# A change to a kernel

A Trainium2 kernel in raw Bass. Each change is traced through the code before it is run; then its result is given, and at the end why.

## The inputs

The reference program's inputs, by name, type and shape:

~~~text
x: float32 [2, 512, 128]
ctx_768: float32 [2, 154, 96]
L0_xattn_Wq: float32 [128, 128]
L0_xattn_bq: float32 [128]
L0_xattn_Wk: float32 [96, 128]
L0_xattn_bk: float32 [128]
L0_xattn_Wv: float32 [96, 128]
L0_xattn_bv: float32 [128]
L0_xattn_Wo: float32 [128, 128]
L0_xattn_bo: float32 [128]
L0_ffn_w_gate: int32 [384, 128]
L0_ffn_w_up: int32 [384, 128]
L0_ffn_w_down: int32 [128, 384]
L1_xattn_W_d2v: float32 [128, 96]
L1_xattn_b_d2v: float32 [128]
L1_xattn_W_img: float32 [128, 128]
L1_xattn_b_img: float32 [128]
L1_xattn_W_txt: float32 [128, 128]
L1_xattn_b_txt: float32 [128]
L1_xattn_W_att0: float32 [64, 128]
L1_xattn_b_att0: float32 [64]
L1_xattn_W_att1: float32 [64, 128]
L1_xattn_b_att1: float32 [64]
L1_xattn_W_f1: float32 [512, 256]
L1_xattn_b_f1: float32 [512]
L1_xattn_W_f2: float32 [128, 512]
L1_xattn_b_f2: float32 [128]
L1_ffn_sim_matrix: float32 [128, 16]
L1_ffn_gates: float32 [16]
L1_ffn_q_proj: float32 [16, 128, 128]
L1_ffn_k_proj: float32 [16, 128, 128]
L1_ffn_v_proj: float32 [16, 128, 128]
L1_ffn_o_proj: float32 [16, 128, 128]
~~~

## The kernel

This version passes the check below. Parts that the changes do not touch are left out, as marked.

~~~python
from contextlib import ExitStack
import concourse.bass as bass
from concourse import mybir
F32 = mybir.dt.float32
BF16 = mybir.dt.bfloat16
F32R = mybir.dt.float32r
I32 = mybir.dt.int32
ALU = mybir.AluOpType
ACT = mybir.ActivationFunctionType
AX = mybir.AxisListType
EPS_LN = 1e-5
CLAMP = 10000.0
MAGIC = 12582912.0
NEG = -1.0e30
R = 128
def build(nc, x, ctx_kv, Wq, bq, Wk, bk, Wv, bv, Wo, bo, w_gate, w_up, w_down,
          W_d2v, b_d2v, W_img, b_img, W_txt, b_txt, W_att0, b_att0, W_att1, b_att1,
          W_f1, b_f1, W_f2, b_f2, sim_matrix, gates, q_proj, k_proj, v_proj, o_proj, out):
    B, T, C = x.shape
    NK, CK = ctx_kv.shape[1:]
    NT = B * T // R
    TB = T // R
    H = 16
    D = C // H
    HG = 4
    NG = H // HG
    NX = 3
    NS = 4
    KM = R
    KT = NK - KM
    KP = 32
    KW = KM + KP
    HC = w_gate.shape[0] // R
    FC = W_f1.shape[0] // R
    E = sim_matrix.shape[1]
    HA = W_att0.shape[0]
    NC = B * NK
    SC0 = float(D) ** -0.5
    SC1 = float(C) ** -0.5
    with ExitStack() as stack:
        def sb(name, shape, dt=F32):
            return stack.enter_context(nc.sbuf_tensor(name, shape, dt))
# ... lines 43 to 48 stand in the diff
                sems[name] = stack.enter_context(nc.semaphore(name))
            return sems[name]
        def low_ready(m):
            if m < 2 * E:
# ... lines 53 to 55 left out
            return S("xlo"), 2 * E + (m - 2 * E) // 2 + 1
        PS = stack.enter_context(nc.psum_tensor("PS", [R, 8, 512], F32))
        def bank(k, n=512, off=0, rows=R):
            return PS[0:rows, k, off:off + n]
# ... lines 60 to 66 stand in the diff
        X = sb("X", [R, NT, C])
        XN = sb("XN", [R, NT, C])
        XNT = sb("XNT", [R, NT * R])
        XB = sb("XB", [R, NT, C])
# ... lines 71 to 74 left out
        SEL = sb("SEL", [96, E, R], BF16)
        WE = sb("WE", [R, E, 3, C])
        OE = sb("OE", [R, E, C])
        SIM = sb("SIM", [R, E])
        SIM2 = sb("SIM2", [R, E])
        simr = sb("simr", [R, E])
# ... lines 81 to 96 left out
        ctxT = eb("ctxT", [CK, B, NK])
        ctxTail = eb("ctxTail", [CK, B, HG, KP])
        Wq_s = eb("Wq_s", [R, C])
        Wk_s = eb("Wk_s", [CK, C])
        Wv_s = eb("Wv_s", [CK, C])
        Wo_s = eb("Wo_s", [R, C])
# ... lines 103 to 120 stand in the diff
        SG = eb("SG", [R, 2, T])
        HH = eb("HH", [R, HC, T])
        WL = [eb("WL0", [R, CK]), eb("WL1", [R, C]), eb("WL2", [R, C]), eb("WL3", [R, C]), eb("WL4", [R, C]),
              eb("WL5", [R, FC * 2 * C]), eb("WL6", [R, FC * R])]
        WQb = [eb(f"WQb{j}", list(WL[j].shape), BF16) for j in range(7)]
        WLt = eb("WLt", [R, FC * 2 * C], BF16)
        WQT = [eb("WQT0", [CK, R], BF16), eb("WQT1", [R, R], BF16), eb("WQT2", [R, R], BF16), eb("WQT3", [R, R], BF16),
               eb("WQT4", [R, R], BF16), eb("WQT5", [R, FC * 2, R], BF16), eb("WQT6", [R, FC, R], BF16)]
        wsum = eb("wsum", [R, 7])
        wsc = eb("wsc", [R, 7])
        wth = eb("wth", [R, 2, 7])
        amax = eb("amax", [R, 6])
# ... lines 133 to 140 left out
        IMG = eb("IMG", [R, NC])
        QI = eb("QI", [R, NC], BF16)
        KA = [eb(f"KA{l}", [R, B, NK]) for l in range(2)]
        KKm = [eb(f"KKm{l}", [R, B, R]) for l in range(2)]
        KKt = [eb(f"KKt{l}", [KT, B, R]) for l in range(2)]
        avg = eb("avg", [R, B])
        avga = eb("avga", [R, 2])
# ... lines 148 to 164 stand in the diff
        WEl = sb("WEl", [R, E, 3, C], F32R)
        OEh = sb("OEh", [R, E, C], F32R)
        OEl = sb("OEl", [R, E, C], F32R)
        XE = sb("XE", [R, NX, T])
        XEh = sb("XEh", [R, NX, T], F32R)
        XEl = sb("XEl", [R, NX, T], F32R)
        RWS = sb("RWS", [R, NT, 96], BF16)
# ... lines 172 to 175 left out
        AOT = sb("AOT", [R, NT * R])
# ... lines 177 to 187 left out
        def _(sp):
            for b in range(B):
                sp.dma_start(X[:, b * TB:(b + 1) * TB, :], x[b].rearrange("(i p) c -> p i c", p=R)).then_inc(S("ld_x"), 16)
            sp.dma_start(CM[:, :, :], ctx_kv[:, 0:KM, :].rearrange("b p c -> p b c")).then_inc(S("ld_ctx"), 16)
            sp.dma_start(CT[:, :, :], ctx_kv[:, KM:NK, :].rearrange("b p c -> p b c")).then_inc(S("ld_ctx"), 16)
# ... lines 193 to 195 left out
            for k, v in enumerate((bq, bk)):
                sp.dma_start(cols[:, k:k + 1], v.rearrange("(p o) -> p o", o=1)).then_inc(S("ld_attn"), 16)
            sp.dma_start(rows_b[:, 0, :], bv.rearrange("(o c) -> o c", o=1).to_broadcast([R, C])).then_inc(S("ld_attn"), 16)
            sp.dma_start(Wo_s[:, :], Wo).then_inc(S("ld_wo"), 16)
            sp.dma_start(rows_b[:, 1, :], bo.rearrange("(o c) -> o c", o=1).to_broadcast([R, C])).then_inc(S("ld_wo"), 16)
# ... lines 201 to 207 left out
                sp.dma_start(OE[:, s:s + 4, :], o_proj[s:s + 4].rearrange("e c h -> c e h")).then_inc(S("ld_oe"), 16)
            for b in range(B):
                sp.wait_ge(S("out_ready"), b + 1)
                sp.dma_start(out[b].rearrange("(i p) c -> p i c", p=R), X[:, b * TB:(b + 1) * TB, :]).then_inc(S("st_out"), 16)
# ... lines 212 to 270 stand in the diff
            ln_rstd(4)
            for b in range(B):
                sl = slice(b * TB, (b + 1) * TB)
                rsqrt(rn[:, sl], ssq[:, sl], vare[:, sl], 1e-12, S("ssq"), S("rn"), TB * (b + 1), R)
            def low_part(m):
# ... lines 276 to 278 left out
                pool.tensor_tensor(XEl[:, m % NX, :], XE[:, m % NX, :], XEh[:, m % NX, :].bitcast(F32), ALU.subtract).then_inc(S("xlo_gpsimd"), 1)
            for e in range(E):
                pool.wait_ge(S("w_hi"), e + 1)
                pool.tensor_tensor(WEl[:, e, :, :], WE[:, e, :, :], WEh[:, e, :, :].bitcast(F32), ALU.subtract).then_inc(S("w_lo"), 1)
            for e in range(0, E, 4):
                pool.wait_ge(S("o_hi"), e // 4 + 1)
                pool.tensor_tensor(OEl[:, e:e + 4, :], OE[:, e:e + 4, :], OEh[:, e:e + 4, :].bitcast(F32), ALU.subtract).then_inc(S("o_lo"), 1)
# ... lines 286 to 288 left out
        def _(act):
            for j, w in enumerate((W_d2v, W_img, W_txt, W_att0, W_att1)):
                act.dma_start(WL[j][0:w.shape[0], :], w).then_inc(S("ld_wl"), 16)
            act.dma_start(WL[5][:, :].rearrange("p (k c) -> p k c", k=FC), W_f1.rearrange("(k p) c -> p k c", p=R)).then_inc(S("ld_wl"), 16)
            act.dma_start(WL[6][:, :], W_f2).then_inc(S("ld_wl"), 16)
            for k, v in enumerate((b_d2v, b_img, b_txt)):
                act.dma_start(cols[:, 2 + k:3 + k], v.rearrange("(p o) -> p o", o=1)).then_inc(S("ld_bl"), 16)
            for k, v in enumerate((b_att0, b_att1)):
                for d in range(2):
                    act.dma_start(cols[d * HA:(d + 1) * HA, 5 + k:6 + k], v.rearrange("(p o) -> p o", o=1)).then_inc(S("ld_bl"), 16)
            with nc.allow_non_contiguous_dma(reason="a bias of 512 values, one per partition and chunk"):
                act.dma_start(bfc[:, :], b_f1.rearrange("(k p) -> p k", p=R)).then_inc(S("ld_bl"), 16)
# ... lines 301 to 306 stand in the diff
                if n < NT * NG:
                    act.wait_ge(S("shifted"), n + 1)
                    if n >= 2:
                        act.wait_ge(S("probs_turned"), n - 1)
# ... lines 311 to 316 stand in the diff
                    if m >= 2:
                        act.wait_ge(S("pv"), m - 1)
                    act.activation(PT0[:, m % 2, :], PS[:, 4:6, :].rearrange("p a b -> p (a b)")[:, 0:(HG + 1) * R],
                                   ACT.Copy).then_inc(S("probsT"), 1)
# ... lines 321 to 325 left out
            for l in range(2):
# ... lines 327 to 329 left out
                for i in range(NT):
                    act.activation(P1[:, i, :], PS[:, i // 2, (i % 2) * NK:(i % 2 + 1) * NK], ACT.Exp, bias=nm1[:, i:i + 1],
                                   scale=SC1, accum_out=den1[:, i:i + 1]).then_inc(S("p1"), 1)
                act.wait_ge(S("p1_turned"), 2 * (l + 1))
                for b in range(B):
                    act.activation(PX1[:, b * T:(b + 1) * T], bank(6 + b, rows=KT), ACT.Copy).then_inc(S("p1_tail"), 1)
            act.wait_ge(S("f1b"), 1)
            for n in range(B * FC):
                b, k = divmod(n, FC)
                act.wait_ge(S("h_sum"), n + 1)
                act.activation(HT[:, k, b * T:(b + 1) * T], bank(n % 4), ACT.Relu, bias=f1b[:, k, b:b + 1],
                               scale=osc[:, 5:6]).then_inc(S("h"), 1)
            act.wait_ge(S("sc"), 6)
            for k in range(FC):
                act.activation(HT[:, k, :], HT[:, k, :], ACT.Copy, scale=rinv[:, 5:6], bias=MAGIC).then_inc(S("h_rnd"), 1)
# ... lines 345 to 351 left out
            def high_part(m):
# ... lines 353 to 355 left out
                act.activation(XEh[:, m % NX, :], XE[:, m % NX, :], ACT.Copy).then_inc(S("xhi"), 1)
            def weight_high(e):
                act.activation(WEh[:, e, :, :], WE[:, e, :, :], ACT.Copy).then_inc(S("w_hi"), 1)
            def causal_scalar(b, t):
                k0 = 3 * b
                if 1 <= t < TB + 1:
# ... lines 362 to 366 left out
                    act.activation(PCT[:, n % 2, 0:(q + 1) * R], bank(k0 + 1, (q + 1) * R), ACT.Copy).then_inc(S("pcT"), 1)
                if t < TB:
# ... lines 369 to 372 left out
                    act.activation(PC[:, n % 2, 0:(t + 1) * R], bank(k0, (t + 1) * R), ACT.Exp, bias=cnm[:, n:n + 1],
                                   scale=SC1, accum_out=cden[:, n:n + 1]).then_inc(S("pc"), 1)
                if t == 0:
                    act.wait_ge(S("v_turned"), b + 1)
                    act.activation(VV[:, b * TB:(b + 1) * TB, :].rearrange("p i c -> p (i c)"), bank(k0 + 2), ACT.Copy).then_inc(S("vv"), 1)
# ... lines 378 to 383 left out
            for m in range(4 * E):
# ... lines 385 to 389 left out
                if ph == 1 and e % 4 == 0:
                    act.activation(OEh[:, e:e + 4, :], OE[:, e:e + 4, :], ACT.Copy).then_inc(S("o_hi"), 1)
                if ph in (1, 2) and e == 0:
                    b = ph - 1
                    act.wait_ge(S("expert"), m)
                    act.activation(qkT[:, 0, b * T:(b + 1) * T], bank(3 * b), ACT.Copy).then_inc(S("qkv_out"), 1)
                    if b:
                        act.wait_ge(S("v_turned"), b)
                    act.activation(VC[:, :], bank(3 * b + 2), ACT.Copy).then_inc(S("qkv_out"), 1)
                if ph in (1, 2) and 1 <= e <= TB + 4:
                    causal_scalar(ph - 1, e - 1)
                if ph == 3 and e == 0:
                    act.wait_ge(S("expert"), m)
                    act.activation(OC[:, :], bank(0), ACT.Copy).then_inc(S("oc"), 1)
            act.wait_ge(S("expert"), 4 * E)
            act.wait_ge(S("oc_turned"), 1)
            act.activation(OC[:, :], bank(1), ACT.Copy).then_inc(S("oc"), 1)
        @block.tensor
        def _(pe):
            def turn(dst, src, n=R, idn=ident):
                return pe.transpose(dst, src, idn[0:n, 0:n])
            def ln_turn(stage, banks):
                for b in range(B):
                    for i in range(TB):
                        t = b * TB + i
# ... lines 415 to 421 stand in the diff
                last = turn(bank(0, KT, b * NK + KM, CK), CT[:, b, :], KT)
            last.then_inc(S("ctxT_ps"), 1)
            ln_turn(1, [1, 2])
            pe.wait_ge(S("ld_attn"), 16 * 6)
            pe.wait_ge(S("ctxT"), 3)
            pe.matmul(bank(3, NC), Wk_s[:, :], ctxT[:, :, :].rearrange("p b k -> p (b k)"), start=True, stop=True).then_inc(S("k_ps"), 1)
            for b in range(B):
                pe.matmul(bank(4, C, b * C), ctxT[:, b, 0:KM], Wv_s[:, :], start=True, stop=True)
                last = pe.matmul(bank(5, C, b * C), ctxTail[:, b, :, :].rearrange("p j k -> p (j k)"), Wv_s[:, :], start=True, stop=True)
            last.then_inc(S("v_ps"), 1)
# ... lines 432 to 453 stand in the diff
                if n >= 1:
                    pe.wait_ge(S("probsT"), n)
                for j in range(HG):
                    turn(bank(4, R, j * R), P0[:, n % 2, j * KM:(j + 1) * KM])
                turn(bank(5, R), P0[:, n % 2, HG * KM:]).then_inc(S("probs_turned"), 1)
            def pv(n):
                i, g = divmod(n, NG)
# ... lines 461 to 465 left out
                pe.matmul(bank(6, HG * w, g * HG * w), PT0[:, n % 2, HG * R:], VT[:, b, g, :, :].rearrange("p j d -> p (j d)"),
                          start=True, stop=False, skip_group_check=True)
                for j in range(HG):
                    last = pe.matmul(bank(6, w, (g * HG + j) * w), PT0[:, n % 2, j * R:(j + 1) * R], VM[:, b, g * HG + j, :],
                                     start=False, stop=j == HG - 1, skip_group_check=True)
                last.then_inc(S("pv"), 1)
            def turn_heads(i):
# ... lines 473 to 478 stand in the diff
                pe.matmul(bank(7, C, R), OT[:, :], Wo_s[:, :], start=True, stop=True).then_inc(S("attn"), 1)
# ... lines 480 to 485 stand in the diff
                    pv(n - 4)
                if n >= 9 and (n - 9) % NG == 0 and (n - 9) // NG < NT:
                    turn_heads((n - 9) // NG)
                if n >= 11 and (n - 11) % NG == 0:
                    project((n - 11) // NG)
# ... lines 491 to 506 left out
            def column_turn(k):
                pe.wait_ge(S("amax"), k + 1)
                pe.transpose(bank(6, R, 0, 1), amax[:, k:k + 1], ident[:, :]).then_inc(S("mxT"), 1)
            def spread(k):
                pe.wait_ge(S("mxr"), k + 1)
                pe.matmul(bank(6, 1), ones[0:1, :], grow[0:1, k:k + 1], start=True, stop=True).then_inc(S("mxb"), 1)
# ... lines 513 to 515 left out
            def context_step(t):
# ... lines 517 to 520 left out
                if t == 2:
                    pe.wait_ge(S("qx0"), 1)
                    pe.matmul(bank(7, NC), WQT[0][:, :], QC[:, :], start=True, stop=True).then_inc(S("bn0"), 1)
                if t == 5:
                    pe.wait_ge(S("qx1"), 1)
                    pe.matmul(bank(7, NC), WQT[1][:, :], QV[:, :], start=True, stop=True).then_inc(S("bn1"), 1)
                if t == 8:
                    pe.wait_ge(S("qx2"), 1)
                    for l in range(2):
                        pe.matmul(bank(7 - l, NC), WQT[3 + l][:, :], QI[:, :], start=True, stop=True).then_inc(S("bn_kv"), 1)
                if t == 9:
                    pe.wait_ge(S("ka"), 2)
                    for l in range(2):
                        for b in range(B):
                            turn(bank(6, R, (2 * l + b) * R), KA[l][:, b, 0:KM])
# ... lines 536 to 542 stand in the diff
                    if t == 0:
                        if b:
                            pe.wait_ge(S("ln2_XT"), b)
                        for i in range(TB):
# ... lines 547 to 570 left out
            for b in range(B):
# ... lines 572 to 574 left out
                pe.matmul(bank(b), WQT[2][:, :], QX[:, b * T:(b + 1) * T], start=True, stop=True).then_inc(S("bn_txt"), 1)
            for l in range(2):
# ... lines 577 to 587 left out
                for b in range(B):
# ... lines 589 to 591 left out
                    pe.matmul(bank(b), KKt[l][:, b, :], PX1[:, b * T:(b + 1) * T], start=False, stop=True).then_inc(S("upd"), 1)
# ... lines 593 to 597 left out
            for n in range(B * FC):
# ... lines 599 to 602 left out
                pe.matmul(bank(n % 4), WQT[5][:, 2 * k, :], QX[:, b * T:(b + 1) * T], start=True, stop=True).then_inc(S("h_sum"), 1)
            spread_max(5)
            pe.wait_ge(S("qh"), FC)
# ... lines 606 to 616 left out
            def weights_row(m):
# ... lines 618 to 620 left out
                pe.matmul(bank(6 + m % 2), SEL[:, e, :], RWT[:, b * T:(b + 1) * T], start=True, stop=True).then_inc(S("wrow"), 1)
# ... lines 622 to 679 left out
                        last = turn(bank(k0 + 1, R, i * R), AO[:, b * TB + i, :])
                    last.then_inc(S("aoT_ps"), 1)
            pe.wait_ge(S("rw_parts"), 1)
            for i in range(NT):
# ... lines 684 to 690 stand in the diff
                ph, e = divmod(m, E)
                if m + 3 < 4 * E:
                    weights_row(m + 3)
                expert(m)
# ... lines 695 to 700 left out
        def _(v):
            chain = [0]
            def link(ins):
                chain[0] += 1
                ins.then_inc(S("v_chain"), 1)
                v.wait_ge(S("v_chain"), chain[0])
# ... lines 707 to 717 left out
            def ln_out(stage, b, k):
                v.wait_ge(S(f"ln{stage}_T"), b + 1)
                v.tensor_copy(XNT[:, b * T:(b + 1) * T], bank(k)).then_inc(S(f"ln{stage}_XT"), 1)
# ... lines 721 to 736 left out
            for b in range(B):
                v.tensor_copy(ctxTail[:, b, :, 0:KT], cps[:, b, KM:NK].unsqueeze(1).to_broadcast([CK, HG, KT])).then_inc(S("ctxT"), 1)
            for b in range(B):
                for i in range(b * TB, (b + 1) * TB):
                    ln_norm(1, i)
            for b in range(B):
# ... lines 743 to 753 stand in the diff
                v.tensor_tensor(VM[:, b, :, 0:D], bank(4, C, b * C).rearrange("p (h d) -> p h d", h=H), bvr, ALU.add)
                for j in range(HG):
                    q = slice(j * KP, (j + 1) * KP)
                    src = bank(5, C, b * C).rearrange("p (g j d) -> p g j d", g=NG, j=HG)
# ... lines 758 to 786 stand in the diff
                    v.wait_ge(S("probs"), n - NS + 1)
                src = PS[:, 2 * (n % 2):2 * (n % 2) + 2, 0:2 * NK]
                v.tensor_scalar(SCL[:, n % NS, :, :].rearrange("p (a h) k -> p a (h k)", a=2), src, CLAMP, -CLAMP, ALU.min, ALU.max)\
                    .then_inc(S("clipped"), 1)
            def row_max(n):
                v.wait_ge(S("clipped"), n + 1)
                v.tensor_reduce(mx[:, n % NS, :], SCL[:, n % NS, :, :], AX.X, ALU.max).then_inc(S("rowmax"), 1)
            def normalise(i):
                v.wait_ge(S("pv"), NG * (i + 1))
# ... lines 796 to 799 left out
                v.tensor_tensor(ON[:, :, :], o[:, :, 0:D], rec0[:, :].unsqueeze(2).to_broadcast([R, H, D]), ALU.mult).then_inc(S("on"), 1)
            def take_heads(i):
                v.wait_ge(S("oT_ps"), i + 1)
                v.tensor_copy(OT[:, :], bank(7, R)).then_inc(S("oT"), 1)
            def add_residual(i):
                v.wait_ge(S("attn"), i + 1)
                v.tensor_tensor(X[:, i, :], bank(7, C, R), XB[:, i, :], ALU.add).then_inc(S("x1"), 1)
                v.wait_ge(S("x1"), i + 1)
                ln_stats(2, i)
            def ternary(j):
                rws = HA if j in (3, 4) else R
                w = WL[j].shape[1]
                link(v.tensor_scalar(WLt[0:rws, 0:w], WL[j][0:rws, :], wth[0:rws, 1, j:j + 1], None, ALU.is_lt))
                v.scalar_tensor_tensor(WQb[j][0:rws, :], WL[j][0:rws, :], wth[0:rws, 0, j:j + 1], WLt[0:rws, 0:w],
                                       ALU.is_gt, ALU.subtract).then_inc(S("wter"), 1)
                v.wait_ge(S("wter"), j + 1)
            for n in range(NT * NG + 8):
                if n >= 8 and (n - 8) % NG == 0 and (n - 8) // NG < NT:
                    normalise((n - 8) // NG)
                if n < NT * NG:
                    clip(n)
                if 1 <= n <= NT * NG:
                    row_max(n - 1)
                if n >= 10 and (n - 10) % NG == 0 and (n - 10) // NG < NT:
# ... lines 824 to 831 stand in the diff
                ln_norm(2, i)
            v.wait_ge(S("ld_ffn"), 48)
            v.tensor_scalar(WGf[:, :, :, :].rearrange("p a k c -> p (a k c)"), WGi[:, :, :, :].rearrange("p a k c -> p (a k c)"),
                            1.0 / 127.0, None, ALU.mult).then_inc(S("wg_f"), 1)
# ... lines 836 to 849 left out
            v.tensor_copy(WQT[5][:, :, :].rearrange("p k c -> p (k c)"), bview(6, FC * 2 * R, 0)).then_inc(S("wterT"), 1)
            v.tensor_copy(WQT[6][:, :, :].rearrange("p k c -> p (k c)"), bview(7, FC * R, 0)).then_inc(S("wterT"), 1)
# ... lines 852 to 854 left out
            def largest(k):
                v.wait_ge(S("mxT"), k + 1)
                v.tensor_reduce(grow[0:1, k:k + 1], bank(6, R, 0, 1), AX.X, ALU.max).then_inc(S("mxr"), 1)
            def step_size(k):
                v.wait_ge(S("mxb"), k + 1)
                link(v.tensor_scalar(isc[:, k:k + 1], bank(6, 1), 1e-8, 1.0 / 127.0, ALU.max, ALU.mult))
                v.reciprocal(rinv[:, k:k + 1], isc[:, k:k + 1]).then_inc(S("sc"), 1)
                v.wait_ge(S("sc"), k + 1)
# ... lines 863 to 870 stand in the diff
                if t in (0, 3, 6):
                    largest(t // 3)
                if t == 1:
                    step_size(0)
                    quantise(QC[:, :], cT, rounded[0:CK, 0:NC], 0, S("qx0"))
                    link(v.tensor_tensor(osc[:, 0:1], isc[:, 0:1], wsc[:, 0:1], ALU.mult))
                if t == 2:
                    v.wait_ge(S("bn0"), 1)
                    link(v.tensor_scalar(VIS[:, :], bank(7, NC), osc[:, 0:1], cols[:, 2:3], ALU.mult, ALU.add))
                    v.tensor_reduce(amax[:, 1:2], VIS[:, :], AX.X, ALU.max, apply_absolute_value=True).then_inc(S("amax"), 1)
# ... lines 881 to 884 left out
                if t == 5:
                    v.wait_ge(S("bn1"), 1)
                    link(v.tensor_scalar(IMG[:, :], bank(7, NC), osc[:, 1:2], cols[:, 3:4], ALU.mult, ALU.add))
                    v.tensor_reduce(amax[:, 2:3], IMG[:, :], AX.X, ALU.max, apply_absolute_value=True).then_inc(S("amax"), 1)
# ... lines 889 to 895 left out
                if t == 8:
                    for l in range(2):
                        v.wait_ge(S("bn_kv"), l + 1)
                        v.tensor_scalar(KA[l][:, :, :].rearrange("p b k -> p (b k)"), bank(7 - l, NC), osc[:, 3 + l:4 + l],
                                        cols[:, 5 + l:6 + l], ALU.mult, ALU.add).then_inc(S("ka"), 1)
# ... lines 901 to 905 left out
            for b in range(B):
                for t in range(HC + 2):
                    if t == 0:
                        v.wait_ge(S("ln2_T"), b + 1)
                        v.tensor_copy(XNT[:, b * T:(b + 1) * T], bank(4)).then_inc(S("ln2_XT"), 1)
                    elif t <= HC:
# ... lines 912 to 916 left out
                        v.tensor_tensor(HH[:, k, :], SG[:, n % 2, :], bank(2 * (n % 2) + 1), ALU.mult).then_inc(S("hid"), 1)
                    else:
                        v.wait_ge(S("ffn"), b + 1)
                        xb = X[:, b * TB:(b + 1) * TB, :].rearrange("p i c -> p (i c)")
                        v.tensor_tensor(xb, xb, bank(5), ALU.add).then_inc(S("x2"), 1)
# ... lines 922 to 925 left out
            for i in range(NT):
                ln_norm(3, i)
            v.wait_ge(S("ln3_xn"), NT)
# ... lines 929 to 935 stand in the diff
            v.wait_ge(S("ln3_XT"), 2)
            for b in range(B):
                sl = slice(b * T, (b + 1) * T)
                quantise(QX[:, sl], XNT[:, sl], RND[:, sl], 3, S("qx3"))
            for b in range(B):
                v.wait_ge(S("bn_txt"), b + 1)
                v.tensor_scalar(FT[:, b * T:(b + 1) * T], bank(b), osc[:, 2:3], cols[:, 4:5], ALU.mult, ALU.add).then_inc(S("fused"), 1)
            for l in range(2):
                v.wait_ge(S("s1"), l + 1)
                link(v.tensor_reduce(mx1[:, :], PS[:, 0:4, 0:2 * NK].rearrange("p a (i k) -> p a i k", i=2), AX.X, ALU.max))
                v.tensor_scalar(nm1[:, :], mx1[:, :], -SC1, None, ALU.mult).then_inc(S("nm1"), 1)
                for i in range(NT):
                    v.wait_ge(S("p1"), l * NT + i + 1)
                    link(v.reciprocal(rd1[:, i:i + 1], den1[:, i:i + 1]))
                    v.tensor_scalar(P1[:, i, :], P1[:, i, :], rd1[:, i:i + 1], 0.1, ALU.mult, ALU.mult).then_inc(S("p1n"), 1)
                for b in range(B):
                    v.wait_ge(S("p1_turned"), 2 * l + b + 1)
                    v.tensor_copy(PM1[:, b * T:(b + 1) * T], bank(4 + b)).then_inc(S("p1_main"), 1)
                for b in range(B):
                    v.wait_ge(S("upd"), 2 * l + b + 1)
                    ft = FT[:, b * T:(b + 1) * T]
                    v.tensor_tensor(ft, ft, bank(b), ALU.add).then_inc(S("fused"), 1)
# ... lines 958 to 960 left out
            v.tensor_reduce(amax[:, 4:5], avga[:, :], AX.X, ALU.max).then_inc(S("amax"), 1)
# ... lines 962 to 965 left out
            for b in range(B):
                sl = slice(b * T, (b + 1) * T)
                quantise(QX[:, sl], FT[:, sl], RND[:, sl], 4, S("qx4"))
            v.wait_ge(S("bn_avg"), 1)
            for k in range(FC):
                last = v.tensor_scalar(f1b[:, k, :], bank(5, B, k * B), osc[:, 5:6], bfc[:, k:k + 1], ALU.mult, ALU.add)
            last.then_inc(S("f1b"), 1)
            v.wait_ge(S("h"), B * FC)
            v.tensor_reduce(amax[:, 5:6], HT[:, :, :].rearrange("p k t -> p (k t)"), AX.X, ALU.max).then_inc(S("amax"), 1)
            largest(5)
            step_size(5)
            link(v.tensor_tensor(osc[:, 6:7], isc[:, 5:6], wsc[:, 6:7], ALU.mult))
# ... lines 978 to 984 stand in the diff
                link(v.scalar_tensor_tensor(X[:, sl, :].rearrange("p i c -> p (i c)"), bank(b), osc[:, 6:7],
                                            XB[:, sl, :].rearrange("p i c -> p (i c)"), ALU.mult, ALU.add))
                for i in range(b * TB, (b + 1) * TB):
# ... lines 988 to 1018 left out
            v.tensor_tensor(g2[:, :, :], g2[:, :, :], wide(r1[:, :]), ALU.subtract).then_inc(S("gshift"), 1)
# ... lines 1020 to 1023 left out
            v.tensor_tensor(RW[:, :, :], g3[:, :, :], wide(r1[:, :]), ALU.mult).then_inc(S("rw"), 1)
            v.wait_ge(S("rw"), 1)
            rws = [RWS[:, :, 32 * k:32 * k + E] for k in range(3)]
# ... lines 1027 to 1030 left out
            v.tensor_tensor(rws[2], g1[:, :, :], rws[1], ALU.subtract).then_inc(S("rw_parts"), 1)
            v.wait_ge(S("rwT_ps"), 1)
            v.tensor_copy(RWT[:, :], bank(6).bitcast(BF16)[0:96, :]).then_inc(S("rwT"), 1)
            def weigh(m):
                ph = m // E
                b = ph % 2
                src = XNT if ph < 2 else AOT
# ... lines 1038 to 1042 left out
                v.tensor_tensor(XE[:, m % NX, :], src[:, b * T:(b + 1) * T], bank(6 + m % 2), ALU.mult).then_inc(S("xe"), 1)
            def low_part(m):
# ... lines 1045 to 1049 left out
                v.tensor_tensor(XEl[:, m % NX, :], XE[:, m % NX, :], XEh[:, m % NX, :].bitcast(F32), ALU.subtract).then_inc(S("xlo"), 1)
# ... lines 1051 to 1067 left out
            def add_out(b):
                v.wait_ge(S("oc_turned"), b + 1)
                xb = X[:, b * TB:(b + 1) * TB, :].rearrange("p i c -> p (i c)")
# ... lines 1071 to 1094 left out
def kernel(**inputs):
# ... lines 1096 to 1105 left out
    shape = tuple(inputs['x'].shape)
# ... lines 1107 to 1110 left out
~~~

## The check

Each version is built for the chip and then run in the instruction-level simulator with its race detector on. The run must end, and the outputs must be finite and agree with the reference within bounds. A version can fail by a data race, a semaphore race, a deadlock, NaN or inf, wrong values, a read of memory that it has not written, or a refusal by the build. The simulator fills memory that was never written with NaN and refuses most reads of bytes that still belong to an earlier tile. The race detector takes semaphore waits and drains, with what follows from them, as order. Queue order serves between TensorE's matmuls and transposes, except in the row-tile case below; on another engine it does not order a compute instruction's write after an earlier compute instruction's read, whatever the distance. It also counts as data races, when nothing orders them, two engines on one PSUM bank and 32-partition quadrant, reads included; two matmuls from different row tiles of one tiling mode into one bank and quadrant; and two Pool instructions in which different Q7 cores both read or both write the same 16 partitions, the cores being counted from each operand's start partition. A wait on an engine's compute instruction covers its earlier compute instructions. Most reads of SBUF or PSUM bytes last written under another tensor's name are refused, padding included.

## Change 1, to the kernel above

~~~diff
--- before.py
+++ after.py
@@ -43,6 +43,9 @@
         early = ExitStack()
         def eb(name, shape, dt=F32):
             return early.enter_context(nc.sbuf_tensor(name, shape, dt))
+        attn_only = ExitStack()
+        def ab(name, shape, dt=F32):
+            return attn_only.enter_context(nc.sbuf_tensor(name, shape, dt))
         sems = {}
         def S(name):
             if name not in sems:
@@ -60,7 +63,7 @@
         ident = sb("ident", [R, R])
         identb = sb("identb", [R, R], BF16)
         ones = sb("ones", [R, R])
-        headmask = sb("headmask", [R, H])
+        headmask = sb("headmask", [R, HG])
         causal = sb("causal", [R, R])
         down16 = sb("down16", [R, E])
         half = sb("half", [R, NT])
@@ -103,18 +106,6 @@
         cols = eb("cols", [R, 8])
         bfc = eb("bfc", [R, FC])
         rows_b = eb("rows_b", [R, 3, C])
-        QT = eb("QT", [R, NT * R])
-        KTs = eb("KTs", [R, B, NK])
-        KBD = eb("KBD", [R, B, H, NK])
-        VM = eb("VM", [R, B, H, D + 1])
-        VT = eb("VT", [R, B, NG, HG, D + 1])
-        SCL = eb("SCL", [R, NS, HG, NK])
-        mx = eb("mx", [R, NS, HG])
-        P0 = eb("P0", [R, 2, HG * KW])
-        PT0 = eb("PT0", [R, 2, (HG + 1) * R])
-        rec0 = eb("rec0", [R, H])
-        ON = eb("ON", [R, H, D])
-        OT = eb("OT", [R, R])
         WGi = eb("WGi", [R, 3, HC, C], I32)
         WGf = eb("WGf", [R, 3, HC, C])
         WGT = eb("WGT", [R, 3, HC, R])
@@ -148,17 +139,37 @@
         avgr = eb("avgr", [R, B])
         QA = eb("QA", [R, B], BF16)
         f1b = eb("f1b", [R, FC, B])
+        QT = ab("QT", [R, NT * R])
+        QTh = ab("QTh", [R, NT * R], F32R)
+        QTl = ab("QTl", [R, NT * R], F32R)
+        QS = ab("QS", [R, NG, NT * R], F32R)
+        KTs = ab("KTs", [R, B, NK])
+        KTh = ab("KTh", [R, B, NK], F32R)
+        KTl = ab("KTl", [R, B, NK], F32R)
+        KS = ab("KS", [R, NG, B, NK], F32R)
+        KBD = ab("KBD", [R, B, NG, HG, NK], F32R)
+        STACK = ab("STACK", [R, NG, 10, KP], F32R)
+        VM = ab("VM", [R, B, H, D + 1])
+        VT = ab("VT", [R, B, NG, HG, D + 1])
+        SCL = ab("SCL", [R, NS, HG, NK])
+        mx = ab("mx", [R, NS, HG])
+        P0 = ab("P0", [R, 2, HG * KW])
+        PT0 = ab("PT0", [R, 2, (HG + 1) * R])
+        rec0 = ab("rec0", [R, H])
+        ON = ab("ON", [R, H, D])
+        OT = ab("OT", [R, R])
+        attn_only.close()
         FT = eb("FT", [R, NT * R])
         RND = eb("RND", [R, NT * R])
         QX = eb("QX", [R, NT * R], BF16)
         QH = eb("QH", [R, FC, NT * R], BF16)
-        HT = KBD[:, :, :, :].rearrange("p b h k -> p (b h k)")[:, 0:FC * NT * R].rearrange("p (k t) -> p k t", k=FC)
+        HT = eb("HT", [R, FC, NT * R])
         mx1 = eb("mx1", [R, NT])
         nm1 = eb("nm1", [R, NT])
         den1 = eb("den1", [R, NT])
         rd1 = eb("rd1", [R, NT])
-        P1 = SCL[:, 0:NT // HG, :, :].rearrange("p a h k -> p (a h) k")
-        PM1 = QT
+        P1 = eb("P1", [R, NT, NK])
+        PM1 = eb("PM1", [R, NT * R])
         PX1 = eb("PX1", [KT, NT * R])
         early.close()
         WEh = sb("WEh", [R, E, 3, C], F32R)
@@ -212,59 +223,66 @@
             sp.wait_ge(S("st_out"), 16 * B)
         @block.gpsimd
         def _(pool):
-            pool.memset(ident[:, :], 0.0).then_inc(S("c0"), 1)
-            pool.memset(ones[:, :], 1.0).then_inc(S("c0"), 1)
-            pool.memset(headmask[:, :], 1.0).then_inc(S("c0"), 1)
-            pool.memset(causal[:, :], 0.0).then_inc(S("c0"), 1)
-            pool.memset(half[:, :], -0.5).then_inc(S("c0"), 1)
-            pool.wait_ge(S("c0"), 5)
-            pool.affine_select(out=ident[:, :], in_=ident[:, :], compare_op=ALU.not_equal, fill=1.0, base=0,
-                               pattern=[[-1, R]], channel_multiplier=1).then_inc(S("c1"), 1)
-            pool.affine_select(out=headmask[:, :], in_=headmask[:, :], compare_op=ALU.is_ge, fill=0.0, base=0,
-                               pattern=[[-D, H]], channel_multiplier=1).then_inc(S("c1"), 1)
-            pool.wait_ge(S("c1"), 2)
-            pool.affine_select(out=headmask[:, :], in_=headmask[:, :], compare_op=ALU.is_ge, fill=0.0, base=D - 1,
-                               pattern=[[D, H]], channel_multiplier=-1).then_inc(S("consts"), 1)
+            chain = [0]
+            def link(ins):
+                chain[0] += 1
+                ins.then_inc(S("p_chain"), 1)
+                pool.wait_ge(S("p_chain"), chain[0])
+            pool.memset(ident[:, :], 0.0).then_inc(S("p_chain"), 1)
+            pool.memset(ones[:, :], 1.0).then_inc(S("p_chain"), 1)
+            pool.memset(headmask[:, :], 1.0).then_inc(S("p_chain"), 1)
+            pool.memset(causal[:, :], 0.0).then_inc(S("p_chain"), 1)
+            chain[0] += 4
+            link(pool.memset(half[:, :], -0.5))
+            link(pool.affine_select(out=ident[:, :], in_=ident[:, :], compare_op=ALU.not_equal, fill=1.0, base=0,
+                                    pattern=[[-1, R]], channel_multiplier=1))
+            pool.tensor_copy(identb[:, :], ident[:, :]).then_inc(S("consts"), 1)
+            for c in range(4):
+                hm = headmask[c * KP:(c + 1) * KP, :]
+                link(pool.affine_select(out=hm, in_=hm, compare_op=ALU.is_ge, fill=0.0, base=0,
+                                        pattern=[[-D, HG]], channel_multiplier=1))
+                link(pool.affine_select(out=hm, in_=hm, compare_op=ALU.is_ge, fill=0.0, base=D - 1,
+                                        pattern=[[D, HG]], channel_multiplier=-1))
             pool.affine_select(out=causal[:, :], in_=causal[:, :], compare_op=ALU.is_ge, fill=NEG, base=0,
                                pattern=[[-1, R]], channel_multiplier=1).then_inc(S("consts"), 1)
-            pool.tensor_copy(identb[:, :], ident[:, :]).then_inc(S("consts"), 1)
             pool.iota(down16[:, :], pattern=[[-1, E]], base=E, channel_multiplier=0,
                       allow_small_or_imprecise_dtypes=True).then_inc(S("consts"), 1)
-            pool.memset(SEL[:, :, :], 0.0).then_inc(S("sel0"), 1)
-            pool.wait_ge(S("sel0"), 1)
-            for k in range(3):
-                part = SEL[32 * k:32 * k + 32, :, :]
-                pool.affine_select(out=part, in_=part, compare_op=ALU.not_equal, fill=1.0, base=0,
-                                   pattern=[[-1, E], [0, R]], channel_multiplier=1).then_inc(S("sel"), 1)
-                pool.wait_ge(S("sel"), k + 1)
             def rsqrt(dst, src, tmp, eps, ready, done, k, n):
                 pool.wait_ge(ready, k)
-                pool.tensor_scalar(tmp, src, 1.0, eps, ALU.mult, ALU.add).then_inc(S("p_eps"), 1)
-                cnt[0] += 1
-                pool.wait_ge(S("p_eps"), cnt[0])
+                link(pool.tensor_scalar(tmp, src, 1.0, eps, ALU.mult, ALU.add))
                 pool.tensor_tensor(dst, tmp, half[0:n, 0:1].to_broadcast(list(dst.shape)) if dst.shape[1] > NT else
                                    half[0:n, 0:dst.shape[1]], ALU.pow).then_inc(done, 1)
-            cnt = [0]
             def ln_batch(stage, b):
                 sl = slice(b * TB, (b + 1) * TB)
                 rsqrt(rstd[:, sl], mv[:, sl, 1], vare[:, sl], EPS_LN, S(f"ln{stage}_var"), S(f"ln{stage}_rstd"), b + 1, R)
             def ln_rstd(stage):
                 for b in range(B):
                     ln_batch(stage, b)
-            pool.wait_ge(S("consts"), 4)
+            pool.wait_ge(S("consts"), 3)
             ln_rstd(1)
+            def spread_keys(b, g):
+                pool.tensor_tensor(KBD[:, b, g, :, :], KS[:, g, b, :].unsqueeze(1).to_broadcast([R, HG, NK]).bitcast(F32),
+                                   headmask[:, :].unsqueeze(2).to_broadcast([R, HG, NK]), ALU.mult).then_inc(S("kbd_gpsimd"), 1)
+            link(pool.memset(SEL[:, :, :], 0.0))
+            for k in range(3):
+                part = SEL[32 * k:32 * k + 32, :, :]
+                link(pool.affine_select(out=part, in_=part, compare_op=ALU.not_equal, fill=1.0, base=0,
+                                        pattern=[[-1, E], [0, R]], channel_multiplier=1))
+            for g in (1, 3):
+                pool.wait_ge(S("k_stack"), g + 1)
+                spread_keys(0, g)
             for n in range(NT * NG):
                 pool.wait_ge(S("rowmax"), n + 1)
                 pool.tensor_tensor(SCL[:, n % NS, :, :], SCL[:, n % NS, :, :], mx[:, n % NS, :].unsqueeze(2).to_broadcast([R, HG, NK]),
                                    ALU.subtract).then_inc(S("shifted"), 1)
+                if n in (3, 5, 7, 9):
+                    spread_keys(1, (n - 3) // 2)
                 if n == NG * TB + 8:
                     ln_batch(2, 0)
             pool.wait_ge(S("sim_sum"), 1)
-            pool.tensor_scalar(SIM2[:, :], SIM2[:, :], 1.0, 1e-12, ALU.mult, ALU.add).then_inc(S("p_sim"), 1)
-            pool.wait_ge(S("p_sim"), 1)
+            link(pool.tensor_scalar(SIM2[:, :], SIM2[:, :], 1.0, 1e-12, ALU.mult, ALU.add))
             for k in range(0, E, NT):
-                pool.tensor_tensor(simr[:, k:k + NT], SIM2[:, k:k + NT], half[:, :], ALU.pow).then_inc(S("p_sim"), 1)
-            pool.wait_ge(S("p_sim"), 1 + E // NT)
+                link(pool.tensor_tensor(simr[:, k:k + NT], SIM2[:, k:k + NT], half[:, :], ALU.pow))
             pool.tensor_tensor(SIMN[:, :], SIM[:, :], simr[:, :], ALU.mult).then_inc(S("simn"), 1)
             ln_batch(2, 1)
             ln_rstd(3)
@@ -301,6 +319,24 @@
             act.dma_start(rows_b[:, 2, :], b_f2.rearrange("(o c) -> o c", o=1).to_broadcast([R, C])).then_inc(S("ld_bl"), 16)
             act.dma_start(SIM[:, :], sim_matrix).then_inc(S("ld_sim"), 16)
             act.dma_start(sigg[:, :], gates.rearrange("(o c) -> o c", o=1).to_broadcast([R, E])).then_inc(S("ld_sim"), 16)
+            act.wait_ge(S("consts"), 1)
+            for k, keep in enumerate((1, 1, 0, 0, 1, 1, 0, 1, 0, 1)):
+                last = act.activation(STACK[:, :, k, :], ident[:, :].rearrange("p (g q) -> p g q", g=NG), ACT.Copy, scale=float(keep))
+            last.then_inc(S("stack"), 1)
+            def query_stack(b, g, k):
+                act.wait_ge(S("q_stack"), NG * b + g + 1)
+                act.activation(QS[:, g, b * T:(b + 1) * T], bank(k), ACT.Copy).then_inc(S("qs"), 1)
+            act.wait_ge(S("keys"), 1)
+            act.activation(KTh[:, :, :], KTs[:, :, :], ACT.Copy).then_inc(S("k_hi"), 1)
+            for b in range(B):
+                act.wait_ge(S("q"), b + 1)
+                act.activation(QTh[:, b * T:(b + 1) * T], QT[:, b * T:(b + 1) * T], ACT.Copy).then_inc(S("q_hi"), 1)
+                if b == 0:
+                    for g in range(NG):
+                        act.wait_ge(S("k_stack_ps"), g + 1)
+                        act.activation(KS[:, g, :, :].rearrange("p b k -> p (b k)"), bank(g, NC), ACT.Copy).then_inc(S("k_stack"), 1)
+            for g in range(NG):
+                query_stack(0, g, 4 + g)
             act.wait_ge(S("ld_sim"), 32)
             act.activation(sigg[:, :], sigg[:, :], ACT.Exp, scale=-1.0).then_inc(S("gate_exp"), 1)
             for n in range(NT * NG + 2):
@@ -311,6 +347,9 @@
                     act.activation(P0[:, n % 2, 0:HG * KM].rearrange("p (j k) -> p j k", j=HG), SCL[:, n % NS, :, 0:KM], ACT.Exp)
                     act.activation(P0[:, n % 2, HG * KM:].rearrange("p (j k) -> p j k", j=HG)[:, :, 0:KT], SCL[:, n % NS, :, KM:NK],
                                    ACT.Exp).then_inc(S("probs"), 1)
+                if n < NG // 2:
+                    query_stack(1, 2 * n, 7)
+                    query_stack(1, 2 * n + 1, 7)
                 if n >= 1 and n - 1 < NT * NG:
                     m = n - 1
                     act.wait_ge(S("probs_turned"), m + 1)
@@ -415,7 +454,7 @@
                         pe.wait_ge(S(f"ln{stage}_xn"), t + 1)
                         last = turn(bank(banks[b], R, i * R), XN[:, t, :])
                     last.then_inc(S(f"ln{stage}_T"), 1)
-            pe.wait_ge(S("consts"), 4)
+            pe.wait_ge(S("consts"), 3)
             pe.wait_ge(S("ld_ctx"), 32)
             for b in range(B):
                 turn(bank(0, KM, b * NK, CK), CM[:, b, :])
@@ -432,22 +471,39 @@
             for b in range(B):
                 pe.wait_ge(S("ln1_XT"), b + 1)
                 pe.matmul(bank(6 + b), Wq_s[:, :], XNT[:, b * T:(b + 1) * T], start=True, stop=True).then_inc(S("q_ps"), 1)
-            pe.wait_ge(S("wabs"), 1)
-            pe.matmul(bank(3, 7), ones[:, :], wsum[:, :], start=True, stop=True).then_inc(S("wsum_ps"), 1)
-            pe.matmul(bank(4, E), ones[:, :], SIM2[:, :], start=True, stop=True).then_inc(S("simsum_ps"), 1)
-            pe.wait_ge(S("sim_sum"), 1)
-            pe.wait_ge(S("kbd"), 2)
+            def stack_rows(k, n, g, blocks, hi, lo):
+                pe.matmul(bank(k, n), STACK[:, g, blocks[0]:blocks[0] + 4, :].rearrange("p c q -> p (c q)"), hi, start=True, stop=False)
+                return pe.matmul(bank(k, n), STACK[:, g, blocks[1]:blocks[1] + 4, :].rearrange("p c q -> p (c q)"), lo, start=False, stop=True)
+            def stack_queries(b, g, k):
+                pe.wait_ge(S("q_lo"), b + 1)
+                sl = slice(b * T, (b + 1) * T)
+                stack_rows(k, T, g, (5, 6), QTh[:, sl], QTl[:, sl]).then_inc(S("q_stack"), 1)
+            pe.wait_ge(S("stack"), 1)
+            pe.wait_ge(S("k_lo"), 1)
+            for g in range(NG):
+                stack_rows(g, NC, g, (0, 2), KTh[:, :, :].rearrange("p b k -> p (b k)"),
+                           KTl[:, :, :].rearrange("p b k -> p (b k)")).then_inc(S("k_stack_ps"), 1)
             pe.wait_ge(S("vaug"), 1)
+            pe.wait_ge(S("q"), B)
+            for g in range(NG):
+                stack_queries(0, g, 4 + g)
             pe.wait_ge(S("ld_wo"), 32)
             def scores(n):
                 i, g = divmod(n, NG)
                 b = i // TB
-                pe.wait_ge(S("q"), b + 1)
+                if i % TB == 0:
+                    pe.wait_ge(S("qs"), NG * b + g + 1)
+                    if b == 0:
+                        pe.wait_ge(S("k_stack"), NG)
+                    if b == 0 and g % 2 == 0:
+                        pe.wait_ge(S("kbd"), g // 2 + 1)
+                    else:
+                        pe.wait_ge(S("kbd_gpsimd"), (g + 1) // 2 if b == 0 else NG // 2 + g + 1)
                 if n >= 2:
                     pe.wait_ge(S("clipped"), n - 1)
                 for a in range(2):
-                    last = pe.matmul(bank(2 * (n % 2) + a, 2 * NK), QT[:, i * R:(i + 1) * R],
-                                     KBD[:, b, HG * g + 2 * a:HG * g + 2 * a + 2, :].rearrange("p h k -> p (h k)"), start=True, stop=True)
+                    last = pe.matmul(bank(2 * (n % 2) + a, 2 * NK), QS[:, g, i * R:(i + 1) * R],
+                                     KBD[:, b, g, 2 * a:2 * a + 2, :].rearrange("p h k -> p (h k)"), start=True, stop=True)
                 last.then_inc(S("scores"), 1)
             def turn_probs(n):
                 pe.wait_ge(S("probs"), n + 1)
@@ -473,6 +529,8 @@
                 pe.wait_ge(S("on"), i + 1)
                 if i >= 1:
                     pe.wait_ge(S("x1"), i)
+                else:
+                    pe.wait_ge(S("sim_sum"), 1)
                 turn(bank(7, R), ON[:, :, :].rearrange("p h d -> p (h d)")).then_inc(S("oT_ps"), 1)
             def project(i):
                 pe.wait_ge(S("oT"), i + 1)
@@ -480,6 +538,14 @@
             for n in range(NT * NG + 8):
                 if n < NT * NG:
                     scores(n)
+                if n < NG:
+                    pe.wait_ge(S("qs"), NG + n)
+                    stack_queries(1, n, 7)
+                if n == 6:
+                    pe.wait_ge(S("wabs"), 1)
+                    pe.wait_ge(S("qs"), 2 * NG)
+                    pe.matmul(bank(7, 7), ones[:, :], wsum[:, :], start=True, stop=True).then_inc(S("wsum_ps"), 1)
+                    pe.matmul(bank(7, E, R), ones[:, :], SIM2[:, :], start=True, stop=True).then_inc(S("simsum_ps"), 1)
                 if 3 <= n < NT * NG + 3:
                     turn_probs(n - 3)
                 if 4 <= n < NT * NG + 4:
@@ -536,7 +602,6 @@
                             last = turn(bank(7, R, (2 * l + b) * R, KT), KA[l][:, b, KM:NK])
                     last.then_inc(S("kk_ps"), 1)
             pe.wait_ge(S("wterT"), 3)
-            pe.wait_ge(S("wsc"), 1)
             pe.wait_ge(S("wgT"), 3)
             for b in range(B):
                 for t in range(HC + 2):
@@ -684,7 +749,6 @@
                 last = turn(bank(6).bitcast(BF16)[0:96, i * R:(i + 1) * R], RWS[:, i, :], R, identb)
             last.then_inc(S("rwT_ps"), 1)
             pe.wait_ge(S("rwT"), 1)
-            pe.wait_ge(S("sel"), 3)
             for m in range(3):
                 weights_row(m)
             for m in range(4 * E):
@@ -743,11 +807,10 @@
                 ln_out(1, b, 1 + b)
             v.wait_ge(S("ld_attn"), 16 * 6)
             v.wait_ge(S("k_ps"), 1)
-            v.wait_ge(S("consts"), 4)
-            link(v.tensor_scalar(KTs[:, :, :].rearrange("p b k -> p (b k)"), bank(3, NC), cols[:, 1:2], None, ALU.add))
-            for b in range(B):
-                v.tensor_tensor(KBD[:, b, :, :], KTs[:, b, :].unsqueeze(1).to_broadcast([R, H, NK]),
-                                headmask[:, :].unsqueeze(2).to_broadcast([R, H, NK]), ALU.mult).then_inc(S("kbd"), 1)
+            v.tensor_scalar(KTs[:, :, :].rearrange("p b k -> p (b k)"), bank(3, NC), cols[:, 1:2], None, ALU.add).then_inc(S("keys"), 1)
+            for b in range(B):
+                v.wait_ge(S("q_ps"), b + 1)
+                v.tensor_scalar(QT[:, b * T:(b + 1) * T], bank(6 + b), cols[:, 0:1], SC0, ALU.add, ALU.mult).then_inc(S("q"), 1)
             v.wait_ge(S("v_ps"), 1)
             bvr = rows_b[:, 0, :].rearrange("p (h d) -> p h d", h=H)
             for b in range(B):
@@ -758,29 +821,34 @@
                     last = v.tensor_tensor(VT[q, b, :, j, 0:D], src[q, :, j, :],
                                            rows_b[:, 0, :].rearrange("p (g j d) -> p g j d", g=NG, j=HG)[q, :, j, :], ALU.add)
             last.then_inc(S("vaug"), 1)
-            for b in range(B):
-                v.wait_ge(S("q_ps"), b + 1)
-                v.tensor_scalar(QT[:, b * T:(b + 1) * T], bank(6 + b), cols[:, 0:1], SC0, ALU.add, ALU.mult).then_inc(S("q"), 1)
+            v.wait_ge(S("k_hi"), 1)
+            v.tensor_tensor(KTl[:, :, :], KTs[:, :, :], KTh[:, :, :].bitcast(F32), ALU.subtract).then_inc(S("k_lo"), 1)
+            for b in range(B):
+                sl = slice(b * T, (b + 1) * T)
+                v.wait_ge(S("q_hi"), b + 1)
+                v.tensor_tensor(QTl[:, sl], QT[:, sl], QTh[:, sl].bitcast(F32), ALU.subtract).then_inc(S("q_lo"), 1)
+            v.wait_ge(S("consts"), 3)
+            for g in (0, 2):
+                v.wait_ge(S("k_stack"), g + 1)
+                v.tensor_tensor(KBD[:, 0, g, :, :], KS[:, g, 0, :].unsqueeze(1).to_broadcast([R, HG, NK]).bitcast(F32),
+                                headmask[:, :].unsqueeze(2).to_broadcast([R, HG, NK]), ALU.mult).then_inc(S("kbd"), 1)
             v.wait_ge(S("ld_wo"), 32)
-            v.tensor_tensor(XB[:, :, :], X[:, :, :], rows_b[:, 1, :].unsqueeze(1).to_broadcast([R, NT, C]), ALU.add).then_inc(S("xb"), 1)
-            v.wait_ge(S("xb"), 1)
-            v.wait_ge(S("ld_wl"), 16 * 7)
-            v.wait_ge(S("ld_sim"), 32)
-            v.wait_ge(S("ld_bl"), 16 * 9)
-            for j in range(7):
-                rws = HA if j in (3, 4) else R
-                v.tensor_reduce(wsum[0:rws, j:j + 1], WL[j][0:rws, :], AX.X, ALU.add, apply_absolute_value=True)
-            v.tensor_tensor(SIM2[:, :], SIM[:, :], SIM[:, :], ALU.mult).then_inc(S("wabs"), 1)
-            v.wait_ge(S("wsum_ps"), 1)
-            for j in range(7):
-                rws = HA if j in (3, 4) else R
-                last = v.tensor_scalar(wsc[:, j:j + 1], bank(3, 1, j), 1.0 / (rws * WL[j].shape[1]), 1e-5, ALU.mult, ALU.max)
-            last.then_inc(S("wsc"), 1)
-            v.wait_ge(S("wsc"), 1)
-            v.tensor_scalar(wth[:, 0, :], wsc[:, :], 0.5, None, ALU.mult)
-            v.tensor_scalar(wth[:, 1, :], wsc[:, :], -0.5, None, ALU.mult).then_inc(S("wth"), 1)
-            v.wait_ge(S("simsum_ps"), 1)
-            v.tensor_copy(SIM2[:, :], bank(4, E)).then_inc(S("sim_sum"), 1)
+            link(v.tensor_tensor(XB[:, :, :], X[:, :, :], rows_b[:, 1, :].unsqueeze(1).to_broadcast([R, NT, C]), ALU.add))
+            def magnitudes(js):
+                for j in js:
+                    rws = HA if j in (3, 4) else R
+                    last = v.tensor_reduce(wsum[0:rws, j:j + 1], WL[j][0:rws, :], AX.X, ALU.add, apply_absolute_value=True)
+                return last
+            def mean_magnitudes():
+                v.wait_ge(S("wsum_ps"), 1)
+                for j in range(7):
+                    rws = HA if j in (3, 4) else R
+                    last = v.tensor_scalar(wsc[:, j:j + 1], bank(7, 1, j), 1.0 / (rws * WL[j].shape[1]), 1e-5, ALU.mult, ALU.max)
+                link(last)
+                v.tensor_scalar(wth[:, 0, :], wsc[:, :], 0.5, None, ALU.mult)
+                link(v.tensor_scalar(wth[:, 1, :], wsc[:, :], -0.5, None, ALU.mult))
+                v.wait_ge(S("simsum_ps"), 1)
+                v.tensor_copy(SIM2[:, :], bank(7, E, R)).then_inc(S("sim_sum"), 1)
             def clip(n):
                 v.wait_ge(S("scores"), n + 1)
                 if n >= NS:
@@ -824,8 +892,20 @@
                     take_heads((n - 10) // NG)
                 if n >= 11 and (n - 11) % NG == 0:
                     add_residual((n - 11) // NG)
-                if n % 4 == 1 and n // 4 < 7:
-                    ternary(n // 4)
+                if n == 1:
+                    v.wait_ge(S("ld_wl"), 16 * 7)
+                    v.wait_ge(S("ld_sim"), 32)
+                    v.wait_ge(S("ld_bl"), 16 * 9)
+                    v.tensor_tensor(SIM2[:, :], SIM[:, :], SIM[:, :], ALU.mult)
+                    magnitudes(range(5))
+                if n == 2:
+                    magnitudes((5,))
+                if n == 3:
+                    magnitudes((6,)).then_inc(S("wabs"), 1)
+                if n == 6:
+                    mean_magnitudes()
+                if n >= 9 and n % 3 == 0 and (n - 9) // 3 < 7:
+                    ternary((n - 9) // 3)
                 if NG * TB + 11 <= n < NG * TB + 11 + TB:
                     ln_norm(2, n - NG * TB - 11)
             for i in range(TB, NT):
@@ -863,8 +943,7 @@
             def quantise(dst, src, tmp, k, done):
                 link(v.tensor_scalar(tmp, src, rinv[0:src.shape[0], k:k + 1], MAGIC, ALU.mult, ALU.add))
                 v.tensor_scalar(dst, tmp, MAGIC, 127.0, ALU.subtract, ALU.min).then_inc(done, 1)
-            v.memset(amax[:, :], 0.0).then_inc(S("am0"), 1)
-            v.wait_ge(S("am0"), 1)
+            link(v.memset(amax[:, :], 0.0))
             cT = ctxT[:, :, :].rearrange("p b k -> p (b k)")
             v.tensor_reduce(amax[0:CK, 0:1], cT, AX.X, ALU.max, apply_absolute_value=True).then_inc(S("amax"), 1)
             def context_step(t):
@@ -929,7 +1008,7 @@
             v.tensor_reduce(amax[:, 3:4], XN[:, :, :].rearrange("p i c -> p (i c)"), AX.X, ALU.max, apply_absolute_value=True).then_inc(S("amax"), 1)
             for b in range(B):
                 ln_out(3, b, b)
-            v.tensor_tensor(XB[:, :, :], X[:, :, :], rows_b[:, 2, :].unsqueeze(1).to_broadcast([R, NT, C]), ALU.add).then_inc(S("xb"), 1)
+            link(v.tensor_tensor(XB[:, :, :], X[:, :, :], rows_b[:, 2, :].unsqueeze(1).to_broadcast([R, NT, C]), ALU.add))
             largest(3)
             step_size(3)
             link(v.tensor_tensor(osc[:, 2:3], isc[:, 3:4], wsc[:, 2:3], ALU.mult))
@@ -978,7 +1057,6 @@
             for k in range(FC):
                 v.wait_ge(S("h_rnd"), k + 1)
                 v.tensor_scalar(QH[:, k, :], HT[:, k, :], MAGIC, 127.0, ALU.subtract, ALU.min).then_inc(S("qh"), 1)
-            v.wait_ge(S("xb"), 2)
             for b in range(B):
                 v.wait_ge(S("bn_f2"), b + 1)
                 sl = slice(b * TB, (b + 1) * TB)
~~~

### Trace

Step 1. Inventory, in diff order.
- Allocation: a new `attn_only` stack holds QT, QTh/QTl, QS, KTs, KTh/KTl, KS, KBD, STACK, VM…OT. It closes before FT, RND, QX, QH, HT, P1, PM1, PX1, which reuse its bytes. headmask becomes [R, HG].
- Pool: one `p_chain` semaphore; `consts` now counts 3; SEL is built without `sel`; `spread_keys` fills part of KBD (`kbd_gpsimd`).
- ScalarE: STACK, KTh, QTh, KS (banks 0-3), QS (banks 4-7, then bank 7 again).
- TensorE: `stack_rows`/`stack_queries`, new waits in `scores`; `wsum`/`SIM2` sums move from banks 3 and 4 to bank 7 at n == 6; `turn_heads(0)` waits on `sim_sum`; waits on `wsc` and `sel` go.
- VectorE: keys/queries reordered, low parts, KBD for g = 0, 2; `magnitudes` at n = 1, 2, 3, `mean_magnitudes` at n = 6, `ternary` from n = 9; `am0` and `xb` become links.

Step 2. Are the stacks numerically right? `keep` is 1,1,0,0,1,1,0,1,0,1. Keys use blocks 0..3 = 1,1,0,0 on hi and 2..5 = 0,0,1,1 on lo, giving rows hi,hi,lo,lo. Queries use 5..8 = 1,0,1,0 on hi and 6..9 = 0,1,0,1 on lo, giving hi,lo,hi,lo. The contraction over 128 rows therefore sums all four products. Block c, row q, selects feature 32g+q. In headmask each 32-partition part keeps h where 8h <= p <= 8h+7, so head 4g+h meets its own 8 features. The values hold.

Step 3. Pool start. Four memsets raise `p_chain` to 4 and the linked memset waits for 5, covering headmask before its selects. The `identb` copy carries no wait of its own. It is followed by the c = 0 select, which starts at partition 0 with the same cores, and whose link covers the copy before the c = 1 select starts at 32. Each headmask and SEL part select is linked, so no two with different cores are loose. `consts` reaches 1 only after ident is written, which is all ScalarE needs for STACK.

Step 4. Does removing `sel` leave SEL unordered? Pool waits on each SEL link before `spread_keys(0, 1)`, whose `kbd_gpsimd` TensorE awaits in `scores(1)`. That precedes every `weights_row`, so SEL is covered.

Step 5. PSUM before the score loop. Key stacks write banks 0-3. Bank 0 was drained under `ctxT` 3, banks 1 and 2 under `ln1_XT`, bank 3 under `keys` → `k_hi` → `k_lo`. Query stacks write banks 4-7: 4 and 5 are released by `vaug`, 6 and 7 by `q` >= 2. `scores(0)` reuses banks 0 and 1 after `k_stack` >= 4, so ScalarE's copies out are finished.

Step 6. Can the reordered start deadlock? VectorE posts `keys`, `q` 1 and 2, `vaug`, then waits `k_hi`, which needs only `keys`. `k_lo` frees the TensorE key stacks; ScalarE posts `k_stack` 1..4 and then `q_hi` 2; VectorE posts `q_lo` 2 and then KBD for g = 0 and 2. Nothing points backwards.

Step 7. Score loop, first trips.
- n = 0: `scores(0)`, `qs` >= 4, then the stack for batch 1 into bank 7 (`q_stack` 5).
- n = 1: `scores(1)` is issued before the wait `qs` >= 5. So VectorE gets `clip(1)`, then `row_max(0)`; Pool posts `shifted` 1; ScalarE's trip 0 posts `qs` 5. TensorE posts `q_stack` 6 and ScalarE `qs` 6.
- n = 2: `scores(2)`, `qs` >= 6, `q_stack` 7; ScalarE's trip 1 posts `qs` 7.
- n = 3: `scores(3)`, `qs` >= 7, `q_stack` 8, then `turn_probs(0)`, which releases ScalarE's wait `probs_turned` >= 1.

No cycle appears. The KBD thresholds agree: batch 0 uses `kbd` 1, 2 and `kbd_gpsimd` 1, 2; batch 1, at n = 16..19, uses 3..6, produced at Pool n = 3, 5, 7, 9.

Step 8. Trip n = 6. TensorE waits `wabs` >= 1 (VectorE n = 3) and `qs` >= 8, so bank 7 has been read out by ScalarE. Then it issues two matmuls in succession:
`pe.matmul(bank(7, 7), ones[:, :], wsum[:, :], ...).then_inc(S("wsum_ps"), 1)`
`pe.matmul(bank(7, E, R), ones[:, :], SIM2[:, :], ...).then_inc(S("simsum_ps"), 1)`
Both outputs cover 128 partitions of bank 7, at columns 0..6 and from column 128 on. The old code used banks 3 and 4.

VectorE's side is `v.wait_ge(S("wsum_ps"), 1)`, then seven `tensor_scalar` reads of `bank(7, 1, j)`. Only after those and the two `wth` instructions does it run `v.wait_ge(S("simsum_ps"), 1)`.

Is the second matmul ordered against those reads? `wsum_ps` fires at completion of the first matmul and says nothing of the second. TensorE has no wait between the two, so the second does not follow the reads. VectorE's `simsum_ps` wait stands after the reads, so they do not follow the second matmul. `scores(6)`, which `clip(6)` awaits, is issued before both matmuls and covers neither.

Disjoint columns do not help. On PSUM the Trainium skill states that a TensorE write and a VectorE read in one bank and 32-partition quadrant collide even at different addresses, and that the guard must go by bank and quadrant. All four quadrants are shared here. The pair is unordered on every schedule.

Step 9. Rest of bank 7. `turn_heads(0)` waits `sim_sum` >= 1, so it follows the SIM2 copy; later trips wait `x1`. This closes the later reuse but not the pair in step 8.

Step 10. Overlaid tensors. FT, HT, P1, PM1 and PX1 have visible writers before the visible reads. RND, QX and QH are likewise written by `quantise` and the `h_rnd` path. The attention buffers underneath have their last use in or before the score loop, which VectorE follows through `attn`. Which buffer `rounded` names stands in left-out lines. The new attention set is near 86 KB at these shapes if NK is about 154. Some allocation lines are left out, so the space total cannot be formed.

Step 11. Removed waits. `wsc` and `wth` become links on VectorE, so `ternary` reads settled thresholds. TensorE's dropped `wsc` wait only mattered for the old bank 3. `xb` as a link covers both XB sums.

Step 12. Weighing. The arithmetic, the semaphore counts and the new stacks trace through. The certain fault is in bank 7: the SIM2 sum matmul runs with no order against VectorE's reads of the `wsum` sums. Space remains a lesser, unsettled risk. The forecast is a data race reported as a PSUM bank conflict.

Verdict before the run: it fails with a data race (chance of passing: 5 in 100).

### Result

The version failed with a data race.

~~~text
PsumBankConflict: PSUM bank conflict (core 0): DVE READ(PS) and the earlier PE WRITE(PS) both use PSUM bank 7, partitions 0-31, and nothing orders them: the earlier instruction is PE instruction #84 and engine DVE is only synchronized with PE instructions through #83.
Prior Instruction I-1129 :  PE Matmult out=[dt.float32@PS_set+3712:[[4096, 128], [1, 16]]] in=[dt.float32@SIM2_set:[[16, 128], [1, 16]], dt.float32@ones_set:[[128, 128], [1, 128]]] start_tensor_calc=True stop_tensor_calc=True tile_size=(128, 128) tile_position=(0, 0)  update:S[simsum_ps]++1
Current Instruction I-2841 : DVE TensorScalarPtr wait:S[wsum_ps]>=1 out=[dt.float32@wsc_set:[[7, 128], [1, 1]]] in=[dt.float32@PS_set+3584:[[4096, 128], [1, 1]], 0.00008138020833333333, 0.00001] op0=AluOpType.mult reverse0=False op1=AluOpType.max reverse1=False apply_transpose=False is_tensor_scalar_addr=False is_scalar_tensor_tensor=False is_tensor_tensor_scan=False negate_second_output=False 
~~~

## Trying a fix

Step 8 found this: PE #84 (I-1129) is the SIM2 matmul into bank 7 at column 128 (3712 - 3584), and I-2841 is the first `wsc` read at column 0, whose `wsum_ps` wait reaches only #83. Waiting for `simsum_ps` before those reads covers both matmuls.

~~~diff
--- before.py
+++ after.py
@@ -842,4 +842,5 @@
             def mean_magnitudes():
                 v.wait_ge(S("wsum_ps"), 1)
+                v.wait_ge(S("simsum_ps"), 1)
                 for j in range(7):
                     rws = HA if j in (3, 4) else R
@@ -848,5 +849,4 @@
                 v.tensor_scalar(wth[:, 0, :], wsc[:, :], 0.5, None, ALU.mult)
                 link(v.tensor_scalar(wth[:, 1, :], wsc[:, :], -0.5, None, ALU.mult))
-                v.wait_ge(S("simsum_ps"), 1)
                 v.tensor_copy(SIM2[:, :], bank(7, E, R)).then_inc(S("sim_sum"), 1)
             def clip(n):
~~~

Both matmuls now complete before VectorE reads bank 7, and `turn_heads(0)` still follows the SIM2 copy through `sim_sum`. The moved wait adds no cycle: TensorE issues both matmuls after `wabs` and `qs`, neither of which depends on `mean_magnitudes`. The build already fits in memory, since the run reached the score loop. The remaining risk is a later fault in the overlaid buffers after the loop, partly in left-out lines. Chance of passing: 85 in 100.

The patched version passed the check.

The run confirms that moving the `simsum_ps` wait closes the conflict and that no later fault was hidden; the patched version was not run on a chip. The patch cures the fault and keeps the whole change, both sums in bank 7 included. It gives up only the overlap of the seven reads with the second matmul, which was the fault itself. The printed code shows no other such place to mend.

## Why change 1 failed

The deciding rule is the check's: two engines in one PSUM bank and 32-partition quadrant need an order, even in disjoint columns. The Trainium skill's PSUM page states the same for the chip. The old kernel protected these lines by using banks 3 and 4.

A run on the chip could give wrong results (not run): that page says colliding reads raise `PSUM_COLLISION` and mostly return wrong data.

The trace in hindsight. The forecast was right, and step 8 decided it.

Step 11 is false where it says the dropped `wsc` wait "only mattered for the old bank 3". The old TensorE code already waited for `sim_sum` before the scores, and VectorE raises that after the `wsc` reads, so bank 3 was covered and the wait was redundant there.

Steps 10 and 12 left the space total open, and step 10 left open which buffer `rounded` names. The patched version keeps the same allocations, so its pass shows for this check that they fit and that the buffer `rounded` names gave no fault.

To carry over. When sums that sat in separate PSUM banks are packed into one bank, check that each access of one engine to that bank and quadrant is ordered before or after each access of another, even where the columns are disjoint. Here either the reads wait for the second matmul, as in the patch, or the second matmul would have to wait for the reads.
